# A change to a kernel

A Trainium2 kernel in raw Bass. Each change is traced through the code before it is run; then its result is given, and at the end why.

## The inputs

The reference program's inputs, by name, type and shape:

~~~text
L0_attn_dense: float32 [32, 256, 128]
L0_attn_adj_rows: int32 [16384]
L0_attn_adj_cols: int32 [16384]
L0_attn_adj_vals: float32 [16384]
L0_attn_wq: float32 [128, 32]
L0_attn_wk: float32 [128, 32]
L0_attn_wv_w: float32 [128, 128]
L0_attn_wv_b: float32 [128]
L0_attn_qkv_w: float32 [128, 1536]
L0_attn_out_w: float32 [512, 128]
L0_attn_out_b: float32 [128]
L0_attn_conv_w: float32 [8, 1, 33, 1]
L0_ffn_rhs: float32 [128, 128]
L1_attn_wq: float32 [128, 128]
L1_attn_bq: float32 [128]
L1_attn_wu: float32 [128, 128]
L1_attn_bu: float32 [128]
L1_ffn_router_w: float32 [128, 8]
L1_ffn_w0_kernel: float32 [8, 128, 688]
L1_ffn_w1_kernel: float32 [8, 128, 688]
L1_ffn_wo_kernel: float32 [8, 688, 128]
~~~

## The kernel

This version passes the check below. Parts that the changes do not touch are left out, as marked.

~~~python
from contextlib import ExitStack
import concourse.bass as bass
from concourse import mybir
F32 = mybir.dt.float32
BF16 = mybir.dt.bfloat16
I32 = mybir.dt.int32
ALU = mybir.AluOpType
ACT = mybir.ActivationFunctionType
AX = mybir.AxisListType
RMAX = bass.bass_isa.ReduceOp.max
RADD = bass.bass_isa.ReduceOp.add
P = 128
D = 128
NB, SEQ = 32, 256
# ... lines 15 to 17 left out
LEAD = 1
# ... lines 19 to 30 left out
E, CAP = 8, 256
# ... lines 32 to 36 left out
AH, AD = 16, 8
AB = SEQ // AH
CT = 256
CB = CT // AB
NC = TG * P // CT
ARENA = 22272
KR = 6 * AD
PB = 8
NPC = TG * P // (PB * AB)
QT = 4 * AB
NQ = 2 * NPC
QUAD = AH * QT
# ... lines 49 to 69 left out
def build(nc, ins, out):
    ctx = ExitStack()
    with ctx:
        def sb(name, shape, dt=F32):
            return ctx.enter_context(nc.sbuf_tensor(name, shape, dt))
        S = Sems(lambda name: ctx.enter_context(nc.semaphore(name)))
# ... lines 76 to 79 left out
        PS = ctx.enter_context(nc.psum_tensor("PS", [P, 8, 512], F32))
        TR = PS[:, 0:2, :].rearrange("p a (t d) -> p (a t) d", d=P)
        H = PS[:, 2:6, :]
        Y = PS[:, 6:8, :]
# ... lines 84 to 93 left out
        pick = sb("pick", [P, 2 * PB], BF16)
        join = sb("join", [P, AD], BF16)
# ... lines 96 to 126 left out
        amax, qscale, qinv = [carve_small((TG,)) for _ in range(3)]
        mxl, sml, rcl = [carve_small((TG,)) for _ in range(3)]
        e18 = carve_small((2, TG))
        gate = [carve_small((2, TG)) for _ in range(2)]
        sel = carve_small((2, TG))
        keep = carve_small((2, TG))
        slot = carve_small((2, TG))
        scf = carve_small((2, TG))
        off = carve_small((2 * (TG + 1), E)).rearrange("p (k t) e -> p k t e", k=2)
        cnt1 = carve_small((E,))
        gidx = [sb("gidx%d" % p, [P, 2, TG], I32) for p in range(2)]
        sidx = [sb("sidx%d" % p, [P, 2, TG], I32) for p in range(2)]
        AR = sb("AR", [P, ARENA])
        class Arena:
            def __init__(self, start):
                self.at = start
            def take(self, shape, dt=F32):
                n = 1
                for v in shape:
                    n *= v
                words = n if dt != BF16 else (n + 1) // 2
                a = AR[:, self.at:self.at + words]
                self.at += words
                assert self.at <= ARENA, self.at
                if dt != F32:
                    a = a.bitcast(dt)
                if len(shape) == 2:
                    a = a.rearrange("p (a b) -> p a b", a=shape[0])
                if len(shape) == 3:
                    a = a.rearrange("p (a b c) -> p a b c", a=shape[0], b=shape[1])
                return a
        ar = Arena(0)
        KA = [ar.take((2, QUAD), BF16) for _ in range(DEPTH)]
        QA = [ar.take((2 * QUAD,), BF16) for _ in range(DEPTH)]
        VA = [ar.take((PB, 2, 32)) for _ in range(2)]
        QP = ar.take((NPC, 3, 2 * QT), BF16)
        EX = Arena(ar.at).take((8, 512))
        hid = [ar.take((HBLK, CAP)) for _ in range(2)]
        gl = [ar.take((512,)) for _ in range(2)]
        osb = ar.take((AH, CT // 4))
        mx = [ar.take((2, PB)) for _ in range(2)]
        mrest, mmid = ar.take((P,)), ar.take((P,), BF16)
        MP = [ar.take((P,), BF16) for _ in range(2)]
# ... lines 170 to 178 stand in the diff
        ohb = ar.take((2, TG * E), BF16)
        raw, lg, t64a, t64b, pos2 = (ar.take((TG, E)), ar.take((TG, E)), ar.take((TG, E)), ar.take((TG, E)),
                                     ar.take((2, TG, E)))
        oh = ar.take((2, TG, E))
        m_end = ar.at
        ar = Arena(0)
        wqkv = ar.take((3 * HEADS * DH,))
        wout = ar.take((4, D))
        qE = ar.take((WQK,))
        kE = ar.take((WQK,))
        wob = ar.take((D,))
        cw = ar.take((4, CONV_K))
        Wadj = ar.take((2, SEQ))
        mT = ar.take((NB * LM,))
        avg = ar.take((SEQ // LSEG // 2,))
        blk = ar.take((P,))
        hmask = ar.take((2, 512))
        ident2 = ar.take((2, P))
        b_keep = ar.at
        er, ecl, ev = ar.take((EC,), I32), ar.take((EC,), I32), ar.take((EC,))
        erf, ecf, evh, evm, evl, evt = [ar.take((EC,)) for _ in range(6)]
        evb = ar.take((EC,), BF16)
        iota = ar.take((SEQ,), BF16)
        iotai = ar.take((SEQ,), I32)
        ER = ar.take((DEEP, SEQ), BF16)
        EK = ar.take((DEEP, SEQ), BF16)
        EV = ar.take((DEEP, 3, SEQ), BF16)
        zrow = ar.take((SEQ,), BF16)
        xq = ar.take((TG, D))
        ar.at = b_keep
        dT0 = ar.take((SEQ,))
        qT0, kT0 = ar.take((4, SEQ)), ar.take((4, SEQ))
        v0 = ar.take((2, 512))
        vTp = ar.take((4, SEQ + 2 * PAD))
        S2 = ar.take((HEADS, 8, LM))
        QL = ar.take((NB * LM,))
        KL = ar.take((NB * LM,))
        p_start = ar.at
        ql0, kl0 = ar.take((4, LM)), ar.take((4, LM))
        XB, XBT, Z, ZT, PTs, U = [ar.take((2, P)) for _ in range(6)]
        bs = ar.take((220,))
        at3 = QL.rearrange("p (h k) -> p h k", h=4)[:, 0:2, :]
        at3T = QL.rearrange("p (h k) -> p h k", h=4)[:, 2:4, :]
# ... lines 222 to 233 left out
        QD = dram("QD", (NPC, 3, P, 2 * QT), BF16)
        KD = dram("KD", (NQ, 3, P, QT), BF16)
        OD = dram("OD", (AD + 1, AH, TG * P))
# ... lines 237 to 246 left out
        for d in range(AD):
            flat.append((bqp[d * AH:(d + 1) * AH, 0:1],
                         ins["L1_attn_bq"].rearrange("(g d o) -> d g o", d=AD, o=1)[d]))
# ... lines 250 to 286 left out
        def ln_act(act, l, g, to=xn):
# ... lines 288 to 290 left out
            def rows(lo):
                if lo == 0:
                    hold(act, S["ln_sc"], l + 1)
# ... lines 294 to 298 left out
        SIDE2 = Y[:, 1, :]
# ... lines 300 to 312 left out
        def turn_act(act, u):
            def half(h):
                act.wait_ge(S["trx"], 2 * u + h + 1)
                act.copy(xnT[:, h * HT * P:(h + 1) * HT * P], SIDE).then_inc(S["xnT"], 1)
# ... lines 317 to 324 left out
        def q_dve(dve, n, g, l, rows, where):
            tmp, side, qT, qI = where
            ch = Chain(dve, S["q_ch"], n * Q_CH)
            def quant():
# ... lines 329 to 335 left out
                if where is ROUND_Q:
# ... lines 337 to 355 left out
        def q_pool(pool, n, where):
            tmp, _, _, qI = where
            hold(pool, S["q_t"], TG * (n + 1))
# ... lines 359 to 381 left out
        def lm_dve(dve, g):
            dve.wait_ge(S["lm_mm"], g + 1)
            dve.tensor_copy(mT[:, bass.ds(g * TG * NLT, TG * NLT)], Y[:, 1, 0:TG * NLT]).then_inc(S["lm_cp"], 1)
        def lm_pe(pe, g):
            pe.wait_ge(S["ln_xn"], TG * (ln2(g) + 1))
            pe.wait_ge(S["lm_cp"], LEAD + g)
            for t in range(TG):
                mm = pe.matmul(Y[:, 1, t * NLT:(t + 1) * NLT], xn[:, t, :], avg, start=True, stop=True)
# ... lines 390 to 439 left out
        def e_turn_act(act, n):
            def half(h):
                act.wait_ge(S["e_tr"], 2 * n + h + 1)
                act.copy(xnT2[:, h * HT * P:(h + 1) * HT * P], SIDE2).then_inc(S["e_xT"], 1)
# ... lines 444 to 542 left out
        def scatter_pool(pool, p, g, before):
            tab = table(p, g)
            hold(pool, S["m_idx%d" % tab], filled(p, g))
            if before is not None:
                for b in range(2):
                    hold(pool, S["m_ld%d" % b], 16 * E // 2 * (before + 1))
# ... lines 549 to 553 left out
        def gather_pool(pool, p, g, n, v):
            hold(pool, S["m_st"], LEAD + 16 * E * (n + 1))
            if not (isinstance(v, int) and v == 0):
                hold(pool, S["m_cmb"], v)
# ... lines 558 to 585 left out
        def experts_dve(dve, n, beside):
            for e in range(E):
                for hp in range(NHP):
                    i = e * NHP + hp
                    beside(i)
                    if n is None:
# ... lines 592 to 599 left out
        def experts_act(act, n, beside):
            def turned(e):
                if e == 0:
                    act.wait_ge(S["m_xt"], n + 1)
                act.copy(xeT[e % 2], PS[:, 0, 0:CAP]).then_inc(S["m_xeT"], 1)
            def across(e):
# ... lines 606 to 609 left out
                act.copy(yT, Y[:, 0, 0:CAP]).then_inc(S["m_yt"], 1)
            def store(p, e):
                if e >= E - 2:
                    act.wait_ge(S["m_yu"], 2 * n + e - (E - 2) + 1)
                act.wait_ge(S["m_st"], LEAD + 16 * (E * n + e))
                act.copy(ysb.rearrange("p a b -> p (a b)"), PS[:, 0, CAP:2 * CAP]).then_inc(S["m_ysb"], 1)
                act.wait_ge(S["m_ysb"], E * n + e + 1)
                act.dma_start(YE[p][e * CAP:(e + 1) * CAP, :].rearrange("(s p) d -> p s d", p=P),
                              ysb).then_inc(S["m_st"], 16)
            p = beside.p
            for e in range(E):
                for hp in range(NHP):
                    i = e * NHP + hp
                    beside(i)
                    if n is None:
# ... lines 625 to 641 left out
            if n is not None:
# ... lines 643 to 645 left out
        def experts_pe(pe, n, beside):
# ... lines 647 to 656 left out
            def second(e):
# ... lines 658 to 660 left out
                for b in range(HBLK):
                    rows = slice(0, P) if b + 1 < HBLK else T1
                    mm = pe.matmul(Y[:, 0, 0:CAP], WO[rows, e, b, :], hid[e % 2][rows, b, :],
# ... lines 664 to 675 left out
            for e in range(E):
                for hp in range(NHP):
                    i = e * NHP + hp
                    beside(i)
                    if n is None:
# ... lines 681 to 700 left out
                if n is not None and e >= 1:
                    second(e - 1)
            if n is not None:
# ... lines 704 to 715 left out
        def experts_open_sp(sp, p, g, n):
            if n is not None:
# ... lines 718 to 720 left out
        def experts_sp(sp, p, n, beside):
            for e in range(E):
                beside(e)
                if n is not None and e >= 2:
                    load_xe(sp, p, n, e)
        A_CH = 2 + NPC * 4 + 4
        NS = NC * CB
        def scored(i):
            return min(NS, i + PB + 6, PB + 2 * (i + 1))
# ... lines 730 to 734 left out
        KP = [tmp[:, 0:TG // 2, :], tmp[:, TG // 2:, :], osb]
        KP = [v.rearrange("p a b -> p (a b)")[:, 0:TG * P // 2].bitcast(BF16) for v in KP]
        def queries(c, b):
            return QA[c % DEPTH].rearrange("p (g b t) -> p b g t", g=AH, b=PB)[:, b]
# ... lines 739 to 742 left out
            ch.link(dve.tensor_tensor(by_piece(r1), by_piece(qTf), QP[:, :, 0, :], ALU.subtract))
            ch.link(dve.tensor_copy(QP[:, :, 1, :], by_piece(r1)))
            dve.tensor_tensor(QP[:, :, 2, :], by_piece(r1), QP[:, :, 1, :], ALU.subtract).then_inc(S["a_qp"], 1)
        def afront_act(act, n):
            def half(h):
                act.wait_ge(S["a_q"], 2 * n + h + 1)
                sl = slice(h * 512, (h + 1) * 512)
                act.activation(qTf[:, sl], SIDE, ACT.Identity, bias=bqp[:, 0:1])
                act.activation(QP[:, h * NPC // 2:(h + 1) * NPC // 2, 0, :], by_piece(SIDE), ACT.Identity,
                               bias=bqp[:, 0:1]).then_inc(S["a_hi"], 1)
            return lambda: half(0), lambda: half(1)
        def afront_pe(pe, n, u):
            def half(h):
                if h == 0:
                    pe.wait_ge(S["xnT"], 2 * u + 2)
                else:
                    pe.wait_ge(S["a_hi"], 2 * n + 1)
                for k in range(2):
                    at = h * 512 + k * CT
                    mm = pe.matmul(SIDE[:, k * CT:(k + 1) * CT], wqT[:, :],
                                   xnT[:, at:at + CT].rearrange("p (j r t) -> p r j t", j=4, r=4),
                                   start=True, stop=True)
                mm.then_inc(S["a_q"], 1)
            return lambda: half(0), lambda: half(1)
        def load_kq(sp, n, c):
            kr = KD[2 * c:2 * c + 2].rearrange("q a (d g) t -> (a d) q (g t)", g=AH)
            qr = QD[c].rearrange("a (d g) t -> (a d) (g t)", g=AH)
            for lo, hi, a in ((0, 24, 0), (24, 40, 0), (40, 48, 0)):
                sp.dma_start(KA[c % DEPTH][lo:hi, :, :], kr[a:a + hi - lo, :, :]
                             ).then_inc(S["a_kq%d" % (c % DEPTH)], 16)
            for lo, hi, a in ((0, 8, 0), (8, 16, 0), (16, 24, 0), (24, 32, 8), (32, 40, 8), (40, 48, 16)):
                sp.dma_start(QA[c % DEPTH][lo:hi, :], qr[a:a + hi - lo, :]).then_inc(S["a_kq%d" % (c % DEPTH)], 16)
        def afront_sp(sp, n):
            sp.wait_ge(S["a_qp"], n + 1)
            sp.dma_start(QD.rearrange("c a p t -> p (c a) t"), QP.rearrange("p c a t -> p (c a) t")
                         ).then_inc(S["a_qd"], 16)
            sp.wait_ge(S["a_kp"], 3 * (n + 1))
            for a in range(3):
                sp.dma_start(KD[:, a].rearrange("q p t -> p q t"), KP[a].rearrange("p (q t) -> p q t", t=QT)
                             ).then_inc(S["a_qd"], 16)
            sp.wait_ge(S["a_qd"], 64 * (n + 1))
            for c in range(DEPTH):
                load_kq(sp, n, c)
        def afront_pool(pool, n):
            hold(pool, S["a_qp"], n + 1)
            if not isinstance(n, int) or n > 0:
                hold(pool, S["a_od"], 64 * NC * n)
            for a in range(3):
                for r in range(2):
                    o = KP[a].rearrange("p (c r x j) -> p r c x j", r=2, x=AB, j=4)[:, r]
                    i = QP[:, :, a, r * QT:(r + 1) * QT].rearrange("p c (j t) -> p c t j", j=4)
                    k = pool.tensor_copy(o, i)
# ... lines 795 to 803 stand in the diff
            R = 2 * PB
            def values(c):
                dve.wait_ge(S["a_vt"], NPC * n + c + 1)
                if c >= 2:
                    dve.wait_ge(S["a_slot"], NS * n + PB * (c - 1) + 3)
                dve.tensor_copy(VA[c % 2].rearrange("p b h w -> p (b h) w")[:, :, 0:AD],
                                side_bank(c).rearrange("p (b d) -> p b d", d=AD)).then_inc(S["a_va"], 1)
            def maxima(c, b):
                if PB * c + b < SEP:
                    dve.wait_ge(S["a_s1"], SEP * n + PB * c + b + 1)
                else:
                    dve.wait_ge(S["a_slot"], NS * n + slot_of(PB * c + b) + 1)
                if b == 0 and c >= 2:
                    dve.wait_ge(S["a_mxT"], NPC * n + c - 1)
                dve.tensor_reduce(mx[c % 2][:, :, b], score_bank(c, b).rearrange("p (h q) -> p h q", h=2), AX.X,
                                  ALU.max).then_inc(S["a_mx"], 1)
            def parts(c):
                dve.wait_ge(S["a_mxT"], NPC * n + c + 1)
                if c >= 2:
                    dve.wait_ge(S["a_slot"], PB * (NPC * n + c - 1))
                mt, hi = side_bank(c)[0:R, :], MP[c % 2][0:R, :]
                ch.link(dve.tensor_scalar(hi, mt, -1.0, None, ALU.mult))
                ch.link(dve.scalar_tensor_tensor(mrest[0:R, :], mt, -1.0, hi, ALU.mult, ALU.subtract))
                ch.step(dve.tensor_copy(MP[c % 2][32:32 + R, :], mrest[0:R, :]))
                ch.link(dve.tensor_copy(mmid[0:R, :], mrest[0:R, :]))
                dve.tensor_tensor(MP[c % 2][64:64 + R, :], mrest[0:R, :], mmid[0:R, :],
                                  ALU.subtract).then_inc(S["a_mp"], 1)
            if beside is None:
                return [lambda b=b: maxima(0, b) for b in range(PB)] + [lambda: parts(0), lambda: values(0)]
            done = PB
            for i in range(NS):
                c, li = divmod(i, PB)
                beside(i)
                if n is None:
                    continue
                for j in range(done, scored(i)):
                    maxima(j // PB, j % PB)
                done = scored(i)
                if c + 1 < NPC:
                    if li == 2:
# ... lines 844 to 859 stand in the diff
                if n is None:
# ... lines 861 to 867 stand in the diff
        def attend_pe(pe, n, beside, stored=None):
            def values(c):
                pe.wait_ge(S["a_mp"], NPC * n + max(c, 1))
                for b in range(PB):
                    for h in range(2):
                        j = b * 2 + h
                        mm = pe.matmul(side_bank(c)[:, j * AD:(j + 1) * AD], keys(c, 3 * AD, h, b),
                                       join[0:3 * AD, :], start=True, stop=True)
                mm.then_inc(S["a_vt"], 1)
            def scores(c, b):
# ... lines 878 to 884 stand in the diff
                    mm = pe.matmul(score_bank(c, b)[:, h * 256:(h + 1) * 256], keys(c, P, h, b),
                                   queries(c, b), start=True, stop=True)
                if PB * c + b < SEP:
                    mm.then_inc(S["a_s1"], 1)
            def maxima(c):
                pe.wait_ge(S["a_mx"], PB * (NPC * n + c + 1))
                if c >= 1:
                    pe.wait_ge(S["a_va"], NPC * n + c + 1)
                pe.transpose(side_bank(c)[0:2 * PB, :], mx[c % 2].rearrange("p a b -> p (a b)"),
                             ident[:, :]).then_inc(S["a_mxT"], 1)
            def shifted(i):
                c, b = divmod(i, PB)
                o = H[:, 2 + i % 2, :]
                if i >= 2:
                    pe.wait_ge(S["a_ex"], NS * n + i - 1)
                for h in range(2):
                    pe.matmul(o[:, h * 256:(h + 1) * 256], keys(c, P, h, b), queries(c, b), start=(h == 0),
                              stop=False, skip_group_check=True)
                if b == 0:
                    pe.wait_ge(S["a_mp"], NPC * n + c + 1)
                for q in range(2):
                    mm = pe.matmul(o.rearrange("p (h q t) -> p q h t", h=2, q=2)[:, q],
                                   pick[0:MROWS, q * PB + b:q * PB + b + 1].broadcast_to([MROWS, P]),
                                   MP[c % 2][0:MROWS, :].rearrange("p (o t) -> p o t", o=1).broadcast_to([MROWS, 2, P]),
                                   start=False, stop=True, skip_group_check=True)
                mm.then_inc(S["a_slot"], 1)
            def products(c, r):
# ... lines 912 to 922 stand in the diff
                if c == NPC - 1 and r == 1:
                    mm.then_inc(S["a_pv"], 1)
            if beside is None:
                return [lambda b=b: scores(0, b) for b in range(PB)] + [lambda: maxima(0), lambda: values(0)]
            done = PB
            for i in range(NS):
                c, li = divmod(i, PB)
                beside(i)
                if n is None:
                    continue
                for j in range(done, scored(i)):
                    scores(j // PB, j % PB)
                done = scored(i)
                shifted(i)
                if c + 1 < NPC:
                    if li == 2:
                        if c == 0:
                            pe.wait_ge(S["m_ysb"], stored)
                        values(c + 1)
                    if li == 5:
                        maxima(c + 1)
                if li == 5:
                    products(c, 0)
                if li == 1 and c >= 1:
                    products(c - 1, 1)
            if n is not None:
                products(NPC - 1, 1)
        def attend_sp(sp, n, beside):
            for c in range(NC):
                beside(c)
                if n is None:
                    continue
                for p in (2 * c, 2 * c + 1):
                    if p + DEPTH < NPC:
                        sp.wait_ge(S["a_slot"], PB * (NPC * n + p + 1))
                        load_kq(sp, n, p + DEPTH)
# ... lines 959 to 965 stand in the diff
            sp.dma_start(nf, OD[0:AD].rearrange("d g t -> (d g) t")).then_inc(S["a_num"], 16)
            for d in range(AD):
                sp.dma_start(xnT[d * AH:(d + 1) * AH, :], OD[AD]).then_inc(S["a_num"], 16)
        def atail_dve(dve, n, g, ch):
            def divide(q):
                sl = slice(q * 256, (q + 1) * 256)
                if q == 0:
                    dve.wait_ge(S["a_num"], 16 * 9 * (n + 1))
                ch.link(dve.reciprocal(xnT[:, sl], xnT[:, sl]))
                dve.tensor_tensor(nf[:, sl], nf[:, sl], xnT[:, sl], ALU.mult).then_inc(S["a_on"], 1)
            def bias():
                xg = X[:, bass.ds(g * TG, TG), :]
                dve.tensor_tensor(xg, xg, bu[:, :].rearrange("p (o d) -> p o d", o=1).broadcast_to([P, TG, D]),
                                  ALU.add).then_inc(S["a_bu"], 1)
            def add(h):
                dve.wait_ge(S["a_bu"], n + 1)
                dve.wait_ge(S["a_y"], 2 * n + h + 1)
                xg = X[:, bass.ds(g * TG + h * HT, HT), :]
                dve.tensor_tensor(xg, xg, side_tiles(), ALU.add).then_inc(S["a_add"], 1)
                if h == 1:
                    dve.wait_ge(S["a_add"], 2 * n + 2)
                    dve.nop().then_inc(S["x_done"], 1)
            return [lambda q=q: divide(q) for q in range(4)] + [lambda: add(0), lambda: add(1), bias]
        def atail_pe(pe, n):
            def half(h):
                pe.wait_ge(S["a_on"], 4 * n + 2 * h + 2)
                if h == 1:
                    pe.wait_ge(S["a_add"], 2 * n + 1)
                for t in range(HT):
                    u = h * HT + t
                    mm = pe.matmul(SIDE[:, t * P:(t + 1) * P], nf[:, u * P:(u + 1) * P], wuT[:, :],
                                   start=True, stop=True)
                mm.then_inc(S["a_y"], 1)
            return lambda: half(0), lambda: half(1)
        def hold(eng, sem, v):
            eng.wait_ge(sem, v)
            eng.sem_inc(S["held"], 1)
        B_STEPS = {
            "b_pe": [("t1", 1), ("qk", 1), ("v", 1), ("a3", 1), ("cs", 1), ("xt", 1), ("a3t", 1), ("a1", 1),
                     ("m3", 1), ("a1t", 1), ("wm", 1), ("o", 1), ("y", 1), ("et", 1), ("qe", 1), ("sc", 1)],
            "b_act": [("dT", 1), ("qT", 1), ("vT", 1), ("a3e", 2), ("ex2", 1), ("XBT", 1), ("a3T", 1),
                     ("a1e", 1), ("a1T", 1), ("qe0", 1), ("eal", 1)],
            "b_dve": [("kT", 1), ("v0", 1), ("nmx3", 1), ("sh", 1), ("sm", 1), ("cmx", 1), ("gm", 1),
                     ("a3n", 1), ("a1s0", 1), ("a1s", 1), ("a1n", 1), ("M3", 1), ("zinv", 1), ("Wm", 2),
                     ("oT", 1), ("enc", 1), ("eT", 1), ("ke0", 1), ("araw", 2), ("nam", 1)],
            "b_pool": [("gall", 1), ("amx", 1), ("ets", 1)],
# ... lines 1012 to 1049 left out
        def b_pe(pe):
# ... lines 1051 to 1065 left out
            for u in range(2):
                mm = pe.matmul(Y[:, u, :], dT0[:, u * P:(u + 1) * P], wqkv[:, 1024:1536], start=True, stop=True)
# ... lines 1068 to 1094 left out
            for c in range(4):
                for j in range(2):
                    mm = pe.matmul(Y[32 * c:32 * c + 32, j, 0:SEQ], ql0[64 * j:64 * j + 64, c, :],
# ... lines 1098 to 1116 left out
            for u in range(2):
                for c in range(4):
                    for j in range(2):
                        mm = pe.matmul(Y[:, j, u * P + c * 32:u * P + c * 32 + 32],
# ... lines 1121 to 1171 left out
            for u in range(2):
                o = Y[:, 0, u * P:(u + 1) * P]
# ... lines 1174 to 1186 left out
            for u in range(2):
                mm = pe.matmul(Y[:, 1, u * SEQ:(u + 1) * SEQ], qe0[0:WQK, u * P:(u + 1) * P], ke0[0:WQK, :],
                               start=True, stop=True)
            mm.then_inc(B("sc")[0], 1)
        def b_act(act):
# ... lines 1192 to 1195 left out
            act.copy(dT0, PS[:, 0, 0:SEQ]).then_inc(B("dT")[0], 1)
# ... lines 1197 to 1201 left out
            act.copy(vTp[:, :, PAD:PAD + SEQ],
                     PS[:, 0:2, :].rearrange("p a (b n) -> p (a b) n", n=SEQ)).then_inc(B("vT")[0], 1)
            for c in range(4):
# ... lines 1205 to 1210 left out
                for i in range(4):
                    act.copy(S2[32 * i:32 * i + 32, 2 * c + 1, :, :],
# ... lines 1213 to 1215 left out
            for hg in range(2):
                act.activation(at3[:, hg, :], Y[:, hg, 0:SEQ], ACT.Exp, bias=nmx3[:, hg:hg + 1],
# ... lines 1218 to 1222 left out
            act.copy(XBT.rearrange("p a b -> p (a b)"), PS[:, 0, 0:2 * P]).then_inc(B("XBT")[0], 1)
            act.wait_ge(*B("a3t", 1))
            act.copy(at3T.rearrange("p a b -> p (a b)"), H[:, 0, :]).then_inc(B("a3T")[0], 1)
# ... lines 1226 to 1228 left out
            act.copy(at1T.rearrange("p a b -> p (a b)"), H[:, 0, :]).then_inc(B("a1T")[0], 1)
# ... lines 1230 to 1232 left out
            with act.Fori(0, PINV) as it:
                act.wait_ge(S["pv_p"], it + 1)
                act.copy(PTs.rearrange("p a b -> p (a b)"), H[:, 1, 0:2 * P]).then_inc(S["pv_pt"], 1)
# ... lines 1236 to 1238 left out
            act.copy(xg0[:, :, :].rearrange("p a b -> p (a b)"), Y[:, 0, 0:2 * P]).then_inc(S["xg0"], 1)
            act.wait_ge(*B("qe", 1))
            act.copy(qe0[0:WQK, :], H[0:WQK, 0, 0:SEQ]).then_inc(B("qe0")[0], 1)
# ... lines 1242 to 1244 left out
        def b_pool(pool):
# ... lines 1246 to 1249 left out
            hold(pool, *B("gm", 1))
            pool.partition_all_reduce(gall, gmx, P, RMAX).then_inc(B("gall")[0], 1)
            hold(pool, *B("araw", 2))
            pool.partition_all_reduce(amx, araw, P, RMAX).then_inc(B("amx")[0], 1)
            hold(pool, *B("eal", 1))
# ... lines 1255 to 1281 left out
        def edges_act(act, g, lo, hi):
            for j in range(lo, hi):
                q = j % DEEP
                hold(act, S["ed_v"], 3 * EG * g + 3 * j + 1)
# ... lines 1286 to 1288 left out
        def b_dve(dve):
# ... lines 1290 to 1299 left out
            dve.tensor_copy(v0, Y).then_inc(B("v0")[0], 1)
# ... lines 1301 to 1311 left out
            ch.link(dve.tensor_reduce(mx3, Y[:, :, 0:SEQ], AX.X, ALU.max))
# ... lines 1313 to 1335 left out
            y4 = Y[:, :, 0:SEQ].rearrange("p j (a k) -> p j a k", k=LM)
# ... lines 1337 to 1396 left out
            for u in range(2):
                dve.tensor_tensor_reduce(out=cacc[:, u, :], in0=Y[:, 1, u * SEQ:(u + 1) * SEQ], in1=Wadj[:, u, :],
# ... lines 1399 to 1410 left out
        EXPERTS = (("m0", 0), ("m1", -2))
# ... lines 1412 to 1414 left out
        class Round:
            def __init__(self, i, r=None):
                self.i, self.r = i, r
            def has(self, d):
                return self.r is not None or 0 <= self.i + d < NG
            def g(self, d):
                return self.i + d if self.r is None else self.r + (self.i + d)
            def run(self, seq, kind, back=0):
                n = 0
                for j in range(FIRST, self.i - back + 1):
                    for name, d in seq:
                        if j == self.i - back and name == kind:
                            return n if self.r is None else self.r * len(seq) + n
                        n += 0 <= j + d < NG
            def heavy(self, kind, d):
                return self.run(EXPERTS, kind) if self.has(d) else None
        class Beside:
            def __init__(self, p=None):
                self.at, self.p = {}, p
            def __call__(self, slot):
                for f in self.at.get(slot, ()):
                    f()
            def put(self, *pairs):
                for slot, f in pairs:
                    self.at.setdefault(slot, []).append(f)
        FIRST_SCORES = [4 + 2 * b for b in range(PB + 2)]
        def hasten(R, heavy, light):
            if R.i != 0:
                return light
            for slot in sorted(light.at):
                heavy.put(*((slot * HP // NS, f) for f in light.at[slot]))
# ... lines 1446 to 1453 left out
        def r1_beside(R):
            if R.has(-2):
                return "m0" if R.r is not None or R.i < NG else "attention" if R.i == NG else "round before"
# ... lines 1457 to 1459 left out
        def round_dve(dve):
            def r1(R):
# ... lines 1462 to 1464 left out
                return [(0, lambda: hold(dve, S["x_done"], NG + R.run(UPDATES, "a", 1) + 1)),
                        (0, ln[0]), (1, ln[1]), (3, ln[2]), *zip((11, 14, 15, 16, 18, 19, 20, 21), rt)]
            def one(R):
# ... lines 1468 to 1470 left out
                if r1_beside(R) == "m0":
                    b.put(*r1(R))
                if R.has(-3):
                    cc = combine_dve(dve, 1, R.g(-3), R.run(SUMS, "c1"))
                    b.put((7, cc[0]), (8, cc[1]), (9, cc[2]), (10, cc[3]))
                n = R.g(-1) if R.has(-1) else None
                ch = None if n is None else Chain(dve, S["a_ch"], n * A_CH + 2)
                if n is not None:
                    b.put(*zip(FIRST_SCORES, attend_dve(dve, n, ch, None)))
                m0, b = b, Beside()
                if R.has(1):
# ... lines 1482 to 1484 left out
                    b.put((8, lambda: hold(dve, S["x_done"], NG + R.run(UPDATES, "q", 1) + 1)),
                          (8, lr[0]), (9, lr[1]), (11, lr[2]), *zip((26, 28, 36, 38, 41, 42, 44, 45), rt))
                b = hasten(R, m0, b)
                if R.has(0):
                    cc = combine_dve(dve, 0, R.g(0), R.run(SUMS, "c0"))
                    b.put((32, cc[0]), (33, cc[1]), (34, cc[2]), (35, cc[3]))
                if r1_beside(R) == "attention":
                    b.put(*r1(R))
# ... lines 1493 to 1495 left out
                if R.has(-1):
                    ta = atail_dve(dve, n, n, ch)
                    b.put((2, ta[6]), (4, ta[0]), (4, ta[1]), (5, ta[2]), (5, ta[3]), (7, ta[4]), (9, ta[5]))
                if R.has(2):
# ... lines 1500 to 1502 left out
                    ee = e_dve(dve, ge, ge)
                    qq = q_dve(dve, NG + ge, ge, L_MAIN + R.run(NORMS, "q"), xn2, ROUND_Q)
                    b.put((0, le[0]), (1, le[1]), (2, le[2]), (9, ee[0]), (10, ee[1]), (12, ee[2]), (13, ee[3]),
                          (13, lambda: hold(dve, S["x_done"], NG + R.run(UPDATES, "e") + 1)),
                          (13, lq_[0]), (14, lq_[1]), (15, lq_[2]), (18, qq[0]), (20, qq[1]), (21, qq[2]), (22, qq[3]))
                if R.has(0):
                    g = R.g(0)
                    la = ln_dve(dve, L_MAIN + R.run(NORMS, "a"), g)
                    b.put((3, lambda: hold(dve, S["x_done"], NG + R.run(UPDATES, "c0") + 1)),
                          (3, la[0]), (4, la[1]), (6, la[2]),
                          (19, lambda: afront_dve(dve, g, Chain(dve, S["a_ch"], g * A_CH))))
                if R.i == NG:
                    b.put(*((late(slot), f) for slot, f in r1(NEXT)))
                experts_dve(dve, R.heavy("m1", -2), b)
                if n is not None:
                    assert ch.k == A_CH - 2
            rounds(dve, one)
        def round_act(act):
            def r1(R):
                g = R.g(-2)
                ln = ln_act(act, L_MAIN + R.run(NORMS, "r1"), g)
                tr = turn_act(act, R.run(TURNS, "r1"))
                return [(2, ln[0]), *zip((4, 4, 5, 5), ln[1:]), (7, tr[0]), (9, tr[1]),
                        (12, lambda: route_act(act, R.run(ROUTES, "r1")))]
            def one(R):
                if R.i == 0:
                    act.wait_ge(S["a_ones"], ONES)
                b = Beside(0)
                if r1_beside(R) == "m0":
                    b.put(*r1(R))
                m0, b = b, Beside()
                if R.has(1):
                    g = R.g(1)
                    lr = ln_act(act, L_MAIN + R.run(NORMS, "r0"), g)
                    t0 = turn_act(act, R.run(TURNS, "r0"))
                    b.put((10, lr[0]))
                    if R.has(-2):
                        b.put((16, lambda: hold(act, S["m_scatter1"], 256 * (R.g(-2) + 1))))
                    elif R.i == 0:
                        b.put((16, lambda: hold(act, S["m_scatter0"], 256)))
                    b.put(*zip((16, 17, 18, 19), lr[1:]), (21, t0[0]), (23, t0[1]),
                          (27, lambda: route_act(act, R.run(ROUTES, "r0"))))
                b = hasten(R, m0, b)
                if r1_beside(R) == "attention":
# ... lines 1547 to 1553 stand in the diff
                    la = ln_act(act, L_MAIN + R.run(NORMS, "a"), g)
                    ta = turn_act(act, R.run(TURNS, "a"))
                    fa = afront_act(act, g)
                    b.put((5, la[0]))
                    if R.has(1):
                        b.put((7, lambda: hold(act, S["m_scatter0"], 256 * (R.g(1) + 1))))
                    b.put(*zip((7, 7, 8, 8), la[1:]), (12, ta[0]), (14, ta[1]), (15, fa[0]), (18, fa[1]))
                if R.has(2):
                    ge = R.g(2)
                    le = ln_act(act, L_MAIN + R.run(NORMS, "e"), ge, xn2)
                    lq_ = ln_act(act, L_MAIN + R.run(NORMS, "q"), ge, xn2)
                    te = e_turn_act(act, ge)
                    ee = e_act(act, ge)
                    if R.has(0):
                        b.put((6, lambda: hold(act, S["m_cmb"], R.run(SUMS, "c0") + 1)))
                    b.put((1, le[0]), *zip((3, 3, 4, 4), le[1:]), (6, te[0]), (7, te[1]),
                          (10, ee[0]), (11, ee[1]), (11, ee[2]), (14, lq_[0]),
                          (16, lambda: act.wait_ge(S["e_fin"], ge + 1)), *zip((16, 16, 17, 17), lq_[1:]))
                if R.i == NG:
                    b.put((late(4), lambda: hold(act, S["m_scatter1"], 256 * (NG - 1))))
                    b.put(*((late(slot), f) for slot, f in r1(NEXT)))
                experts_act(act, R.heavy("m1", -2), b)
            rounds(act, one)
        def round_pe(pe):
            def r1(R):
                u = R.run(TURNS, "r1")
                tr = turn_pe(pe, L_MAIN + R.run(NORMS, "r1"), u)
                rt = route_pe(pe, u, R.run(ROUTES, "r1"))
                return [(6, tr[0]), (8, tr[1]), (10, rt[0]), (17, rt[1])]
            def one(R):
                b = Beside()
                if r1_beside(R) == "m0":
                    b.put(*r1(R))
                n = R.g(-1) if R.has(-1) else None
                if n is not None:
                    if R.has(1):
                        b.put((FIRST_SCORES[0], lambda: pe.wait_ge(S["x_done"], NG + R.run(UPDATES, "q", 1) + 1)))
                    b.put(*zip(FIRST_SCORES, attend_pe(pe, n, None)))
                m0, b = b, Beside()
                if R.has(1):
                    g = R.g(1)
                    t0 = turn_pe(pe, L_MAIN + R.run(NORMS, "r0"), R.run(TURNS, "r0"))
                    rt = route_pe(pe, R.run(TURNS, "r0"), R.run(ROUTES, "r0"))
                    b.put((20, t0[0]), (22, t0[1]), (24, rt[0]), (40, rt[1]))
                b = hasten(R, m0, b)
                if r1_beside(R) == "attention":
                    b.put(*r1(R))
                experts_pe(pe, R.heavy("m0", 0), m0)
                attend_pe(pe, n, b, E * R.run(EXPERTS, "m1"))
                b = Beside()
                if R.has(-1):
                    ta = atail_pe(pe, n)
                    b.put((6, ta[0]), (8, ta[1]))
                if R.has(2):
# ... lines 1608 to 1611 left out
                    b.put((5, te[0]), (6, te[1]), (8, ee[0]), (9, ee[1]), (20, qq[0]), (21, qq[1]), (22, qq[2]))
                if R.has(0):
# ... lines 1614 to 1616 left out
                    if R.has(-1):
                        b.put((11, lambda: pe.wait_ge(S["a_add"], 2 * n + 2)))
                    b.put((11, tr[0]), (13, tr[1]), (15, fa[0]), (17, fa[1]))
                if n is not None and R.has(-2):
                    pe.wait_ge(S["a_osb"], 4 * NC * (n + 1))
                if R.i == NG:
                    b.put(*((late(slot), f) for slot, f in r1(NEXT)))
                experts_pe(pe, R.heavy("m1", -2), b)
            rounds(pe, one)
        ONES = 4 * DEPTH + 2 * 3
        def ones_pool(pool):
# ... lines 1628 to 1634 left out
            for k in range(2):
                ch.link(pool.memset(VA[k], 0.0))
                ch.link(pool.memset(VA[k][:, :, :, AD:AD + 1], 1.0))
                ch.link(pool.memset(MP[k], 0.0))
            assert ch.k == ONES
        def round_pool(pool):
            def one(R):
                def settled():
                    if R.has(1):
                        hold(pool, S["x_done"], NG + R.run(UPDATES, "q", 1) + 1)
                if R.has(-2) and R.i == NG + 1:
                    scatter_pool(pool, 1, R.g(-2), R.run(EXPERTS, "m1", 1))
                if R.has(-3):
                    settled()
                    gather_pool(pool, 1, R.g(-3), R.run(EXPERTS, "m1", 1), R.run(SUMS, "c1"))
                if R.has(-2) and R.i != NG + 1:
                    scatter_pool(pool, 1, R.g(-2), R.run(EXPERTS, "m1", 1) if R.has(-3) else None)
                if R.has(0) and R.i != 0:
                    settled()
                    gather_pool(pool, 0, R.g(0), R.run(EXPERTS, "m0"), R.run(SUMS, "c0"))
                if R.has(1):
                    scatter_pool(pool, 0, R.g(1), R.run(EXPERTS, "m0") if R.has(0) else None)
# ... lines 1657 to 1666 left out
        def round_sp(sp):
            def one(R):
                b = Beside()
                if R.has(-3):
# ... lines 1671 to 1675 left out
                    b.put((5, store))
                experts_sp(sp, 0, R.heavy("m0", 0), b)
                b = Beside()
                if R.has(-2):
                    b.put((NC - 1 if R.i == NG else 1, lambda: experts_open_sp(sp, 1, R.g(-2), R.heavy("m1", -2))))
                attend_sp(sp, R.g(-1) if R.has(-1) else None, b)
                b = Beside()
                if R.has(-1):
                    b.put((3, lambda: atail_sp(sp, R.g(-1))))
                experts_sp(sp, 1, R.heavy("m1", -2), b)
                if R.has(1):
                    experts_open_sp(sp, 0, R.g(1), R.run(EXPERTS, "m0", -1))
# ... lines 1688 to 1694 left out
        def _(sp):
            for name in ("x_load", "lm_cp", "m_st"):
                sp.sem_inc(S[name], LEAD)
            sp.sem_inc(S["ed_mm"], DEEP)
            with sp.Fori(0, NG) as g:
                sp.wait_ge(S["x_load"], LEAD + 16 * g)
# ... lines 1701 to 1712 left out
        def _(pool):
# ... lines 1714 to 1752 left out
            ch.step(pool.tensor_tensor(pick[0:MROWS, :], identb[0:MROWS, 0:2 * PB], identb[0:MROWS, 32:32 + 2 * PB],
                                       ALU.add))
            ch.link(pool.tensor_tensor(join[0:3 * AD, :], identb[0:3 * AD, 0:AD], identb[0:3 * AD, AD:2 * AD],
                                       ALU.add))
            ch.step(pool.tensor_tensor(pick[0:MROWS, :], pick[0:MROWS, :], identb[0:MROWS, 64:64 + 2 * PB], ALU.add))
            ch.link(pool.tensor_tensor(join[0:3 * AD, :], join[0:3 * AD, :], identb[0:3 * AD, 2 * AD:3 * AD],
# ... lines 1759 to 1768 left out
            pool.tensor_copy(tmp[:, 7, :].rearrange("p (d g) -> p d g", g=AH),
                             tmp[:, 2, :].rearrange("p (g d) -> p d g", g=AH)).then_inc(S["w_pm"], 1)
# ... lines 1771 to 1775 left out
        def _(act):
# ... lines 1777 to 1784 left out
            act.copy(wqT[:, :].rearrange("p (d g) -> p d g", g=AH),
                     TR[:, 0, :].rearrange("p (g d) -> p d g", g=AH)).then_inc(S["w_cp"], 1)
            act.copy(wuT[:, :], TR[:, 1, :]).then_inc(S["w_cp"], 1)
# ... lines 1788 to 1790 left out
            def first_act(g):
# ... lines 1792 to 1796 left out
                if not last:
                    hold(act, S["q_t"], TG * (g + 1))
# ... lines 1799 to 1804 left out
                hold(act, S["lm_cp"], LEAD + g)
# ... lines 1806 to 1815 left out
        def _(dve):
# ... lines 1817 to 1831 left out
            dve.tensor_copy(qrhs[:, :], Y[:, 0, 0:64].bitcast(BF16)).then_inc(S["r_cp"], 1)
            dve.tensor_copy(RS[:, :], Y[:, 1, 0:P]).then_inc(S["r_cp"], 1)
# ... lines 1834 to 1836 left out
            dve.wait_ge(S["x_load"], LEAD + 16)
            for part in ln_dve(dve, 0, 0):
                part()
            def first_dve(g):
# ... lines 1841 to 1845 left out
                if not last:
                    hold(dve, S["x_load"], LEAD + 16 * (g + 2))
# ... lines 1848 to 1860 left out
                hold(dve, S["x_done"], g + 1)
# ... lines 1862 to 1874 left out
        def _(pe):
# ... lines 1876 to 1883 left out
            pe.transpose(Y[:, 0, 0:64].bitcast(BF16), tmp[:, 4, 0:64].bitcast(BF16), identb[:, :])
            pe.matmul(Y[:, 1, 0:P], tmp[:, 6, :], tmp[:, 5, :], start=True, stop=True).then_inc(S["r_tr"], 1)
# ... lines 1886 to 1922 left out
~~~

## The check

Each version is built for the chip and then run in the instruction-level simulator with its race detector on. The run must end, and the outputs must be finite and agree with the reference within bounds. A version can fail by a data race, a semaphore race, a deadlock, NaN or inf, wrong values, a read of memory that it has not written, or a refusal by the build. The simulator fills memory that was never written with NaN and refuses most reads of bytes that still belong to an earlier tile.

## Change 1, to the kernel above

~~~diff
--- before.py
+++ after.py
@@ -170,9 +170,11 @@
         qTf = tmp[:, :, :].rearrange("p a b -> p (a b)")
         r1 = xn[:, :, :].rearrange("p a b -> p (a b)")
         xe = [ar.take((2, D)) for _ in range(2)]
+        sums = Arena(ar.at).take((AH, CT // 4))
         xeT = [ar.take((CAP,)) for _ in range(2)]
         ysb = ar.take((2, D))
         yT = ar.take((CAP,))
+        OS = (sums, osb)
         yg = ar.take((2, TG, D))
         xn2 = ar.take((TG, D))
         tmp2, xnT2 = yg[:, 0], yg[:, 1].rearrange("p t d -> p (t d)")
@@ -795,9 +797,11 @@
                     if r == 1:
                         k.then_inc(S["a_kp"], 1)
         def score_bank(c, b):
-            if c >= 1:
-                return H[:, b % 2, :]
-            return Y[:, 1, :]
+            if c == 0:
+                return Y[:, 1, :]
+            return (H[:, 0, :], H[:, 1, :], Y[:, 1, :])[(PB * (c - 1) + b) % 3]
+        def sum_bank(r):
+            return Y[:, 0, r % 2 * 256:(r % 2 + 1) * 256].rearrange("p (g t) -> p g t", g=AH)
         def side_bank(c):
             return Y[:, 1, 0:P] if c == 0 else PS[:, 0, 0:P]
         def attend_dve(dve, n, ch, beside):
@@ -844,16 +848,18 @@
                         values(c + 1)
                     if li == 6:
                         parts(c + 1)
-        def attend_act(act, n, beside):
+        def attend_act(act, n, beside, stored=None):
             def out(c, r):
                 if 4 * c + r + 1 < NQ:
                     act.wait_ge(S["a_slot"], NS * n + 4 * (4 * c + r) + 7)
                 else:
                     act.wait_ge(S["a_pv"], n + 1)
-                if r == 0 and c >= 1:
-                    act.wait_ge(S["a_od"], 64 * (NC * n + c))
-                act.copy(osb[:, :, r * AB:(r + 1) * AB],
-                         Y[:, r % 2, 0:256].rearrange("p (g t) -> p g t", g=AH)).then_inc(S["a_osb"], 1)
+                if r == 0 and c == 0:
+                    act.wait_ge(S["m_st"], stored)
+                if r == 0 and c >= 2:
+                    act.wait_ge(S["a_od"], 64 * (NC * n + c - 1))
+                act.copy(OS[c % 2][:, :, r * AB:(r + 1) * AB],
+                         sum_bank(r)).then_inc(S["a_osb"], 1)
             for i in range(NS):
                 c, li = divmod(i, PB)
                 beside(i)
@@ -861,7 +867,7 @@
                     continue
                 act.wait_ge(S["a_slot"], NS * n + i + 1)
                 act.activation(EX[:, li, :], H[:, 2 + i % 2, :], ACT.Exp, scale=A_SCALE).then_inc(S["a_ex"], 1)
-                if i % 4 == 3 and i > 4:
+                if i % 4 == 2 and i > 4:
                     out(i // 16 if i % 16 > 4 else i // 16 - 1, (i // 4 - 1) % 4)
             if n is not None:
                 out(NC - 1, 3)
@@ -878,7 +884,7 @@
                 if b == 0:
                     pe.wait_ge(S["a_kq%d" % (c % DEPTH)], 16 * 9 * (NPC // DEPTH * n + c // DEPTH + 1))
                 if c >= 1:
-                    pe.wait_ge(S["a_mx"], PB * (NPC * n + c) + b - 1)
+                    pe.wait_ge(S["a_mx"], PB * (NPC * n + c) + b - 2)
                 elif b >= 1:
                     pe.wait_ge(S["a_mx"], PB * NPC * n + b)
                 for h in range(2):
@@ -912,11 +918,11 @@
                 pe.wait_ge(S["a_ex"], PB * (NPC * n + c) + 4 * r + 4)
                 if r == 0:
                     pe.wait_ge(S["a_va"], NPC * n + c + 1)
-                if c >= 1:
-                    pe.wait_ge(S["a_osb"], 2 * (NPC * n + c) + r - 1)
+                if c >= 1 or r == 1:
+                    pe.wait_ge(S["a_osb"], 2 * (NPC * n + c) + r)
                 for h in range(2):
                     for j in range(4):
-                        mm = pe.matmul(Y[32 * j:32 * j + 32, r, 0:256], VA[c % 2][:, 4 * r + j, h, :],
+                        mm = pe.matmul(Y[32 * j:32 * j + 32, 0, r * 256:(r + 1) * 256], VA[c % 2][:, 4 * r + j, h, :],
                                        EX[:, 4 * r + j, h * 256:(h + 1) * 256],
                                        start=(h == 0), stop=(h == 1), skip_group_check=True,
                                        tile_position=(0, 32 * j))
@@ -959,7 +965,7 @@
                 sp.wait_ge(S["a_osb"], 4 * (NC * n + c + 1))
                 for j in range(4):
                     sp.dma_start(OD[:, :, c * CT + j * 64:c * CT + (j + 1) * 64],
-                                 osb[32 * j:32 * j + AD + 1, :, :]).then_inc(S["a_od"], 16)
+                                 OS[c % 2][32 * j:32 * j + AD + 1, :, :]).then_inc(S["a_od"], 16)
         nf = tmp[:, :, :].rearrange("p a b -> p (a b)")
         def atail_sp(sp, n):
             sp.wait_ge(S["a_od"], 64 * NC * (n + 1))
@@ -1547,7 +1553,7 @@
                     b.put(*r1(R))
                 experts_act(act, R.heavy("m0", 0), m0)
                 n = R.g(-1) if R.has(-1) else None
-                attend_act(act, n, b)
+                attend_act(act, n, b, LEAD + 16 * E * R.run(EXPERTS, "m1"))
                 b = Beside(1)
                 if R.has(0):
                     g = R.g(0)
~~~

### Trace

1. Diff in order.
- Arena: `sums` overlays the words from `ar.at`, ahead of `xeT`, `ysb` and `yT`; `OS = (sums, osb)`.
- `score_bank`: pieces c >= 1 rotate over H[:,0], H[:,1] and Y[:,1]. `sum_bank(r)` is a half of Y bank 0.
- `attend_act`: new wait on `m_st`; the `a_od` wait moves one chunk back; the copy goes `sum_bank(r)` to `OS[c % 2]`; `out` runs at i % 4 == 2.
- `scores`: the `a_mx` wait goes from b - 1 to b - 2.
- `products`: output in Y bank 0, half r; `a_osb` wait is now 2c + r.
- `attend_sp`: stores from `OS[c % 2]`.
- `round_act`: passes LEAD + 16 * E * run("m1").

2. Space of `sums`. Take (16, 64) is 1024 words. Below it lie `xeT` 2 x 256, `ysb` 256 and `yT` 256, also 1024. The overlay ends exactly at `yg`, and the arena does not grow.

3. Does writing `sums` hit the m0 experts' live data? The first write is out(0,0), after `act.wait_ge(S["m_st"], stored)`. run("m1") counts every expert pass before this m1, the m0 of the round included, so all its stores have landed. `ysb` is read only by those stores. `yT` and `xeT` feed PE work that precedes the last `ysb` copy. That entry is closed by the `m_st` wait.

4. The `out` schedule, NS = 64 (TG * P = 1024, as NC * CT). It fires at i = 6, 10, 14, ..., 62, fifteen times, then out(3,3) after the loop: sixteen in all.
- i = 6: out(0,0) waits `a_slot` 7; ACT already waited 7. products(0,0) is issued at PE i = 5, before shifted(6), and matmuls complete in order, so the sums are there.
- i = 18: i % 16 = 2, out(0,3), `a_slot` 19; products(1,1) is at PE i = 17.
- i = 62: out(3,2).

5. Does the PE wait on `a_osb` deadlock? products(0,1) at i = 9 waits 1, from ACT i = 6, which needs `a_slot` 7. products(1,0) at 13 waits 2, from i = 10. products(7,1) waits 15, from i = 62, and then `a_pv` releases out(3,3). No cycle. The same wait means ACT has left bank Y0 before PE writes its other half, so the shared bank does not collide. The start flag clears bits only of a finished half; its data stay, as the Trainium skill's PSUM page says.

6. Score rotation against `a_mx`. Let j = 8c + b. Banks for j = 8, 9, 10, 11 are H0, H1, Y1, H0. scores(1,3), j = 11, waits `a_mx` 8 + 1 = 9 (relative to the round), so maxima j = 8 has read H0. In general j waits j - 2 maxima, covering j - 3. Reuse inside the rotation is closed. With two scores per slot at first, the pair at slot i waits at most 7 + 2i, covering scores of slot i - 1, so no stall forms either.

7. What does the first Y1 use of the rotation, j = 10, follow? Before it Y1 holds the side bank of piece 0: `return Y[:, 1, 0:P] if c == 0 else PS[:, 0, 0:P]`.
- PE: values(0) waits `a_mp` for parts(0), writes Y1[:, 0:128], increments `a_vt`.
- DVE: values(0) waits `a_vt`, then `tensor_copy(VA[0]..., side_bank(0)...)` reads Y1 and increments `a_va`.
- PE: attend, i = 0: scored(0) = min(64, 14, 10) = 10, so scores(1,0) and (1,1) go to H0 and H1; shifted(0) waits `a_mp`, already met.
- PE: i = 1: scored(1) = 12; scores(1,2) writes all of Y1.

Its wait is `a_mx` >= PB * (NPC * n + 1) + 2 - 2, that is, the eight maxima of piece 0. Those precede both parts(0) and values(0) on DVE, so the wait says nothing about the copy.

8. Can another PE wait cover it? `a_va` is waited on by maxima(1) at li = 5 and products(0,0) at i = 5, both after i = 1. scores(1,3) waits for maxima(1,0), which follows values(0) on DVE, but comes after scores(1,2). The values(1) waits come at li = 2. `a_kq` in scores is a DMA count, waited only at b == 0. So within the printed attention code nothing orders the write after the read.

9. Could the expert work between slot 22 (values(0)) and attend order it? In middle rounds the experts' lines are left out, so this is possible. At R.i == NG, however, `has(0)` is false, `heavy("m0", 0)` is None, and the m0 loops run only the beside items; `n = R.g(-1)` is still an attention. PE then runs values(0) and goes straight into attend. Its r1 items begin at slot 6, after i = 1. So in that round PE's write of Y1 and DVE's read of Y1 are unordered: same bytes, same bank and quadrants. The Trainium skill's PSUM page calls that a collision, which the hardware does not arbitrate.

10. Exit of `sums`. OS[0] serves chunks 0 and 2. Chunk 2 is stored by SP after out(2,3). out(3,0) now waits `a_od` 64 * (4n + 2), only chunks 0 and 1. The following m1 experts run `act.copy(xeT[e % 2], ...)` after `m_xt`, into the first words of `sums`. SP waits for all of `a_od` only in `atail_sp`, put at slot 3. No printed ACT wait before that copy covers chunk 2's stores, so their reads of `sums` partitions are unordered with the write. Left-out lines in the transpose path could add a wait, so this is second in strength.

11. Reuse of OS inside a round: chunk 2 waits chunk 0's stores (c - 1 = 1), chunk 3 waits chunk 1's. That holds.

12. Operand legality: ScalarE copies PSUM fp32 to SBUF fp32; each matmul output is 256 columns inside one bank at partitions 32j. Nothing for the build to refuse.

13. Weighing. No hang or build refusal shows. The strongest fault is Y1: scores(1,2) overwrites the piece-0 value sums without waiting on `a_va`, certain to be unordered at R.i == NG. The `xeT` overlay is a second access of the same kind. Timing would often hide both, but a race detector should report them before values go wrong. The forecast is a data race.

Verdict before the run: it fails with a data race (chance of passing: 6 in 100).

### Result

The version failed with a semaphore race.

~~~text
SemaphoreRace: Activation (I-3971) waits for semaphore $123 a_od >= 64, which can be met by SP (I-201) (incremented it to 16), SP (I-202) (incremented it to 32), SP (I-203) (incremented it to 48), SP (I-204) (incremented it to 64) and also by SP (I-226) (incremented it to 80), SP (I-227) (incremented it to 96), SP (I-228) (incremented it to 112), SP (I-229) (incremented it to 128): on hardware the wait may pass after either.
~~~

## Trying a fix

The message says that Activation's wait `a_od` >= 64 can be met by I-201 to I-204, which count to 64, or by I-226 to I-229, which count to 128: four stores each, so chunks 0 and 1. The changed wait, `64 * (NC * n + c - 1)` at c = 2, lets ACT fill `osb` while chunk 0's stores fly. SP then issues chunk 1's stores after `a_osb` alone, so their increments follow neither that wait nor chunk 0's increments. Before, ACT's wait for the preceding chunk ordered them. SP must finish chunk c - 1 before issuing chunk c; this keeps both buffers. The unordered accesses of steps 7 to 10 need mending too: `a_va` before scores(1, 2), and chunk 2's stores before ACT's `xeT` copy.

~~~diff
--- before.py
+++ after.py
@@ -872,4 +872,5 @@
             if n is not None:
                 out(NC - 1, 3)
+                act.wait_ge(S["a_od"], 64 * (NC * n + NC - 1))
         def attend_pe(pe, n, beside, stored=None):
             def values(c):
@@ -886,4 +887,6 @@
                 if c >= 1:
                     pe.wait_ge(S["a_mx"], PB * (NPC * n + c) + b - 2)
+                    if c == 1 and b == 2:
+                        pe.wait_ge(S["a_va"], NPC * n + 1)
                 elif b >= 1:
                     pe.wait_ge(S["a_mx"], PB * NPC * n + b)
@@ -964,4 +967,6 @@
                         load_kq(sp, n, p + DEPTH)
                 sp.wait_ge(S["a_osb"], 4 * (NC * n + c + 1))
+                if c >= 1:
+                    sp.wait_ge(S["a_od"], 64 * (NC * n + c))
                 for j in range(4):
                     sp.dma_start(OD[:, :, c * CT + j * 64:c * CT + (j + 1) * 64],
~~~

SP's wait orders each chunk's increments after the previous chunk's, so each `a_od` threshold has one meaning. ACT's last wait, 64 * (NC * n + 3), covers chunk 2's reads of `sums`. The `a_va` wait needs only values(0), which DVE runs before its attention loop, so no cycle appears. No space changes. The main risk is a left-out user of Y bank 1 during attention, or a bank that `SIDE` names; the printed banks suggest neither. Chance of passing: 83 in 100.

The patched version passed the check.

The run confirms that the combined patch passes; no hunk was run alone, so the `a_va` wait and ACT's last wait are not proven, and nothing was run on a chip. SP's wait cures the reported fault, but two chunks' stores can no longer be in flight together. Its "must" is too strong: a semaphore per buffer would also do. Nor does the c = 2 wait let ACT fill `osb`: `if r == 0 and c >= 2:` frees chunk 1 from waiting, and c = 2 refills `sums`.

## Why change 1 failed

The Trainium skill's DMA page gives the deciding rule: one semaphore per in-flight slot, since a later DMA's early completions can fill an earlier one's count. An increment that a `>=` wait does not count is safe when it is ordered after the wait or after the increments that the wait counted. Before the change it was ordered after the wait: later stores needed ACT's own later copies.

A chip could be harmed: out(2,0) could overwrite `sums` while chunk 0 is still being read (not run).

The trace in hindsight. Step 11 went wrong: "chunk 2 waits chunk 0's stores (c - 1 = 1)… That holds." It counted increments and assumed that they arrive in chunk order. Step 10 makes the same assumption where it reads `64 * (4n + 2)` as "only chunks 0 and 1": chunk 2's stores can already be in flight at that wait too, though its conclusion about chunk 2 stands. By step 4's schedule out(1,3) runs at i = 34 and brings `a_osb` to 8, which releases chunk 1's stores before ACT's wait at i = 38.

The Y1 overlap of steps 7 to 9 was not the reported fault, so step 13's forecast of a data race named the wrong kind. Its reasoning holds against the printed lines, but step 9 could pin it only at R.i == NG, while a wait for 64 belongs to n = 0, an earlier round. Whether the detector would report it was not run. The patched version closes it with `pe.wait_ge(S["a_va"], NPC * n + 1)`, and guards step 10's `xeT` overlay with `act.wait_ge(S["a_od"], 64 * (NC * n + NC - 1))`.

To carry over. When a change to double buffering relaxes a DMA-counted wait by one transfer, check whether the newer transfer's increments on the same semaphore are still ordered after the wait or after the older transfer's increments; if they are ordered after neither, the count no longer identifies which transfer has landed.
